# A change to a kernel

A Trainium2 kernel in raw Bass. Each change is traced through the code before it is run; then its result is given, and at the end why.

## The inputs

The reference program's inputs, by name, type and shape:

~~~text
x: float32 [8, 256, 256]
ctx_2048: float32 [8, 256, 512]
itok_Bx1_68_817: int32 [8, 1]
mask_BxS2_fk1: float32 [8, 256]
mask_BxS2_ik0: int32 [8, 256]
mask_BxS2_if0: int32 [8, 256]
L0_attn_wq_w: float32 [256, 256]
L0_attn_wk_w: float32 [256, 256]
L0_attn_wv_w: float32 [256, 256]
L0_attn_q_norm_w: float32 [256]
L0_attn_k_norm_w: float32 [256]
L0_attn_alpha_w: float32 [1, 16384]
L0_attn_theta_w: float32 [1, 16384]
L0_attn_eta_w: float32 [1, 16384]
L0_attn_mem_w0: float32 [512, 256]
L0_attn_mem_w1: float32 [256, 512]
L0_attn_mem_ln_w: float32 [256]
L0_xattn_W_src: float32 [512, 512]
L0_xattn_b_src: float32 [512]
L0_xattn_W_tgt: float32 [256, 256]
L0_xattn_b_tgt: float32 [256]
L0_xattn_W_out: float32 [256, 512]
L0_xattn_b_out: float32 [256]
L0_ffn_Wg: float32 [8, 256, 256]
L0_ffn_Wu: float32 [8, 256, 256]
L0_ffn_Wd: float32 [8, 256, 256]
L0_ffn_Wr: float32 [256, 8]
L0_ffn_temperature: float32 [1]
L1_attn_W_toP: float32 [256, 128]
L1_attn_W_U: float32 [256, 128, 4]
L1_attn_W_F: float32 [256, 128]
L1_attn_W_V: float32 [128, 4]
L1_attn_W_lam: float32 [128, 64]
L1_attn_B_mat: float32 [128, 64]
L1_attn_C_mat: float32 [64, 128]
L1_attn_W_fromP: float32 [128, 256]
L1_xattn_b: float32 [256]
L1_ffn_router_w: float32 [32, 256]
L1_ffn_router_bias: float32 [32]
L1_ffn_gate_w: float32 [32, 128, 256]
L1_ffn_up_w: float32 [32, 128, 256]
L1_ffn_down_w: float32 [32, 256, 128]
L1_ffn_sgate_w: float32 [512, 256]
L1_ffn_sup_w: float32 [512, 256]
L1_ffn_sdown_w: float32 [256, 512]
L2_attn_Wq: float32 [256, 256]
L2_attn_Wk: float32 [256, 256]
L2_attn_Wv: float32 [256, 256]
L2_attn_Wo: float32 [256, 256]
L2_attn_ln_w: float32 [256]
L2_attn_ln_b: float32 [256]
L2_xattn_b: float32 [1]
L2_ffn_w_gate: int32 [768, 256]
L2_ffn_w_up: int32 [768, 256]
L2_ffn_w_down: int32 [256, 768]
L3_attn_Wq: float32 [256, 256]
L3_attn_bq: float32 [256]
L3_attn_Wk: float32 [256, 256]
L3_attn_bk: float32 [256]
L3_attn_Wv: float32 [256, 256]
L3_attn_bv: float32 [256]
L3_attn_Wo: float32 [256, 256]
L3_attn_bo: float32 [256]
L3_attn_Wq_lsr: float32 [16, 16, 32]
L3_attn_Wk_lsr: float32 [16, 16, 32]
L3_xattn_W_in: float32 [256, 256]
L3_xattn_b_in: float32 [256]
L3_xattn_g_res: float32 [256]
L3_xattn_g_init: float32 [512]
L3_ffn_w1: float32 [256, 1024]
L3_ffn_b1: float32 [1024]
L3_ffn_w2: float32 [1024, 256]
L3_ffn_b2: float32 [256]
~~~

## The kernel

This version passes the check below. Parts that the changes do not touch are left out, as marked.

~~~python
import math
from contextlib import ExitStack
import numpy as np
import concourse.bass as bass
from concourse import mybir
F32 = mybir.dt.float32
I32 = mybir.dt.int32
ALU = mybir.AluOpType
ACT = mybir.ActivationFunctionType
AX = mybir.AxisListType
P = 128
B, S, D = 8, 256, 256
N = B * S
NT = N // P
NG = 4
GT = N // NG
NEG = -1.0e30
PHASES = tuple(range(12))
# ... lines 19 to 35 left out
STATE = [("w0T", 1024), ("w1", 1024), ("w1T", 1024), ("ln", 256)]
def total(cols):
    return sum(c for _, c in cols)
class Engine:
    def __init__(self, sem):
        self.sem, self.n, self.items, self.seen = sem, 0, [], {}
    def wait(self, *after):
        for t in after:
# ... lines 44 to 49 left out
            if self.seen.get(sem.name, 0) < v:
                self.seen[sem.name] = v
                self.items.append((None, sem, v))
    def __call__(self, fn, *after, inc=True):
# ... lines 54 to 56 left out
        self.items.append((fn, self.sem if inc else None, 1))
        return (self.sem, self.n) if inc else None
    def now(self):
        return (self.sem, self.n) if self.n else None
    def play(self, eng):
        for fn, sem, v in self.items:
            if fn is None:
                eng.wait_ge(sem, v)
            else:
                ins = fn(eng)
                if sem is not None:
# ... lines 68 to 73 left out
        self.ap, self.free, self.done = ap, None, None
class Ring:
    def __init__(self, aps):
        self.slots, self.i = [a if isinstance(a, Slot) else Slot(a) for a in aps], 0
    def take(self):
        s = self.slots[self.i % len(self.slots)]
        self.i += 1
        return s
def program(nc, a, out):
    with ExitStack() as ctx:
# ... lines 84 to 87 left out
        V, A, G, T, SP = (Engine(sem(n)) for n in ("s_dve", "s_act", "s_pool", "s_pe", "s_sp"))
        banks = [Slot(ctx.enter_context(nc.psum_tensor(f"ps{i}", [P, 512], F32))[:, :]) for i in range(8)]
        X = sb("X", NT * D)[:, :].rearrange("p (t d) -> p t d", d=D)
        XN = sb("XN", NT * D)[:, :].rearrange("p (t d) -> p t d", d=D)
        XT = sb("XT", 2 * N)[:, :].rearrange("p (k n) -> p k n", k=2)
        RING = sb("RING", 16 * 768)
        WA = [sb("WA0", 4608), sb("WA1", 4608)]
        CST = sb("CST", total(MISC))
        SML = sb("SML", 1024)
        SCRN = 14848
        SCR = sb("SCR", SCRN)
# ... lines 99 to 104 left out
        C = carve(CST, MISC)
        ident, ones = C["ident"], C["ones"]
        def scratch(start=0):
            at = [start]
            def get(cols):
                at[0] += cols
                assert at[0] <= SCRN, at[0]
                return SCR[:, at[0] - cols:at[0]]
# ... lines 113 to 118 left out
        def dma(flow, dst, src, *after):
            flow.n += 16
            SP.wait(*after)
            SP.items.append((lambda e: e.dma_start(dst, src), flow.sem, 16))
# ... lines 123 to 125 left out
        def group(ps, pairs, *after, inc=True):
            for i, (l, r) in enumerate(pairs):
                t = mm(ps, l, r, i == 0, i == len(pairs) - 1, *(after if i == 0 else ()),
                       inc=inc and i == len(pairs) - 1)
            return t
        def tr(ps, src, *after, inc=False):
            return T(lambda e: e.transpose(ps, src, ident), *after, inc=inc)
        def tt(q, o, i0, i1, op, *after):
            return q(lambda e: e.tensor_tensor(o, i0, i1, op), *after)
        def ts(q, o, i0, s1, s2, op0, op1, *after):
            if op1 is None:
                return q(lambda e: e.tensor_scalar(o, i0, s1, None, op0), *after)
            return q(lambda e: e.tensor_scalar(o, i0, s1, s2, op0, op1), *after)
        def stt(o, i0, s, i1, op0, op1, *after):
            return V(lambda e: e.scalar_tensor_tensor(o, i0, s, i1, op0, op1), *after)
        def ttr(o, i0, i1, scale, init, op0, op1, acc, *after):
            return V(lambda e: e.tensor_tensor_reduce(out=o, in0=i0, in1=i1, scale=scale, scalar=init, op0=op0,
                                                      op1=op1, accum_out=acc), *after)
        def act(o, i, f, *after, bias=0.0, scale=1.0, acc=None):
            if acc is None:
                return A(lambda e: e.activation(o, i, f, bias=bias, scale=scale), *after)
            return A(lambda e: e.activation(o, i, f, bias=bias, scale=scale, accum_out=acc), *after)
        def cp(q, o, i, *after):
            if q is A:
                return A(lambda e: e.activation(o, i, ACT.Copy), *after)
            return q(lambda e: e.tensor_copy(o, i), *after)
# ... lines 152 to 155 left out
        def inv_root(o, i, scale, eps, *after):
            n = o.shape[1]
            t = ts(G, o, i, scale, eps, ALU.mult, ALU.add, *after)
            return tt(G, o, o, C["mhalf"][:, 0:n], ALU.pow, t)
        def bc(ap, n):
            return ap.unsqueeze(2).to_broadcast([P, ap.shape[1], n])
        def rows(ap, n):
            return ap.unsqueeze(1).to_broadcast([P, n, ap.shape[1]])
# ... lines 164 to 174 left out
        def load_weights(p, *after):
            if p > 11 or p not in PHASES:
                return
            W[p] = carve(WA[p % 2], WCOLS[p])
            n = total(WCOLS[p])
            if n:
                dst = WA[p % 2][:, 0:n]
                w_tok[p] = dma(f_w[p], dst.bitcast(I32) if p == 8 else dst, a[f"w{p}"], *after)
            else:
                w_tok[p] = None
# ... lines 185 to 188 left out
        sml = SML[:, 160:1024]
# ... lines 190 to 194 left out
        class Norm:
# ... lines 196 to 200 left out
            def scale(self, g):
# ... lines 202 to 215 left out
            def __getitem__(self, g):
                self.scale(g)
                self.flip(g)
                return self.tx[g]
        class Store:
            def ready(self, g, *after):
                dma(f_o, out[:, 4 * g:4 * g + 4, :], X[:, 4 * g:4 * g + 4, :], *after)
            def scale(self, g):
                pass
            tick = lambda self: None
        ring_now, now, nxt = [None], [None], [None]
        def begin(ring):
            ring_now[0] = ring
            return now[0], now[0].tn
        def tick():
            now[0].tick()
            nxt[0].tick()
        def final(g, *after):
            if g == NG - 1:
                if isinstance(nxt[0], Norm):
                    for i in range(NG - 1):
                        nxt[0][i]
                barrier_tok[0] = barrier()
            nxt[0].ready(g, *after)
            if g == NG - 1:
                nxt[0].scale(g)
        barrier_tok = [None]
        def turn_tiles(src, g, ring, *after):
            done = []
            for k in range(2):
                b = ring.take()
                for i in range(4):
                    t = tr(b.ap[:, i * P:(i + 1) * P], src[:, 4 * g + i, k * P:(k + 1) * P], b.free, *after, inc=i == 3)
                b.free = evac(XT[:, k, g * GT:(g + 1) * GT], b.ap, t)
                done.append(b.free)
            return done
        def tok(t):
            return slice(t * P, (t + 1) * P)
        def psum(*which):
            return Ring([banks[i] for i in which])
        def l0_attn(w, tw):
            R = psum(*range(8))
            tx, tn = begin(R)
            kv = RING[:, 0:8192].rearrange("p (i c) -> p i c", c=512)
            kT = RING[:, 8192:12288].rearrange("p (k n) -> p k n", k=2)
            get = scratch()
            st = carve(get(total(STATE)), STATE)
            t_st = dma(f_d[0], SCR[:, 0:total(STATE)], a["state"])
            w0T = st["w0T"].rearrange("p (k n) -> p k n", k=2)
            w1 = st["w1"].rearrange("p (k n) -> p k n", k=2)
            w1T = st["w1T"].rearrange("p (m n) -> p m n", m=4)
            ln = st["ln"]
            sp = get(1024 + 1024 + 256)
# ... lines 269 to 291 stand in the diff
            for c in range(4):
# ... lines 293 to 299 stand in the diff
            th, be, et, gs = (sml[:, o:o + 16] for o in (48, 64, 80, 96))
            u1 = act(th, b.ap[:, 0:16], ACT.Sigmoid, t)
            th_t = ts(V, th, th, 0.01 * 2.0 / (512 * 256), None, ALU.mult, None, u1)
            u2 = red(gs[:, 0:4], b.ap[:, 64:96].rearrange("p (c b) -> p c b", b=8), ALU.add, t)
            u3 = red(gs[:, 4:8], b.ap[:, 128:160].rearrange("p (c b) -> p c b", b=8), ALU.add, t)
# ... lines 305 to 343 stand in the diff
            DD = get(1024).rearrange("p (j n) -> p j n", j=4)
            DN = get(1024).rearrange("p (j n) -> p j n", j=4)
# ... lines 346 to 400 stand in the diff
                    for j in range(4):
# ... lines 402 to 431 stand in the diff
                b.free = u = cp(V, nrm[:, 1:2], b.ap[:, 0:1], t)
                u = G(lambda e: e.tensor_tensor(nrm[:, 1:2], nrm[:, 1:2], nhalf, ALU.pow), u, t_half)
# ... lines 434 to 504 stand in the diff
            SM = Ring([get(512).rearrange("p (q k) -> p q k", q=2) for _ in range(4)])
            PB = Ring([get(512).rearrange("p (q k) -> p q k", q=2) for _ in range(4)])
            PT = Ring([get(512).rearrange("p (k q) -> p k q", k=2) for _ in range(3)])
            MX = Ring([sml[:, 4 * i:4 * i + 4] for i in range(6)])
            RW = Ring([sml[:, 32 + 32 * i:32 + 32 * i + 2 * nh] for i in range(2)])
            RC = Ring([sml[:, 96 + 32 * i:96 + 32 * i + 2 * nh] for i in range(2)])
            items = [(b, h) for b in range(B) for h in range(nh)]
            per = 128 // dk
            hm = C["m16"] if dk == 16 else C["m32"]
            pend, rowsum, outs, qm = {}, {}, {}, {}
            kn = [P, 2 * P] if causal else [2 * P, 2 * P]
            preps = {0: prep(0)}
            posts = []
            def finish(g):
                for _ in g:
                    pass
            def mask_q(b, h):
                if h == 0:
                    finish(preps[b])
                src, tq = q_of(b, h)
                d = QM.take()
                qm[(b, h)] = (d, ts(G, d.ap, src, hm[:, h % per:h % per + 1], qscale, ALU.mult, ALU.mult, d.free, tq))
            def scores(b, h):
# ... lines 528 to 530 left out
                d, tq = qm.pop((b, h))
                kk, tk = k_of(b, h)
                for q in range(2):
                    t = mm(s.ap[:, q * 256:q * 256 + kn[q]], d.ap[:, tok(q)], kk[:, 0:kn[q]], True, True, s.free, tq, tk,
                           inc=q == 1)
# ... lines 536 to 538 left out
                for q in range(2):
                    ma, tm = mask_of(b, q)
                    u = ttr(sm.ap[:, q, 0:kn[q]], src[:, q, 0:kn[q]], ma, 1.0, -3.0e38, ALU.add, ALU.max,
                            m.ap[:, q:q + 1], t, m.free, sm.free, tm)
                s.free = u
                u = ts(V, m.ap[:, 2:4], m.ap[:, 0:2], -scale, None, ALU.mult, None, u)
                pb = PB.take()
                for q in range(2):
                    u2 = act(pb.ap[:, q, 0:kn[q]], sm.ap[:, q, 0:kn[q]], ACT.Exp, u, pb.free, rw.free,
                             bias=m.ap[:, 2 + q:3 + q], scale=scale, acc=rw.ap[:, 2 * h + q:2 * h + q + 1])
                m.free = sm.free = rw.done = u2
                pend[(b, h)] = (pb, u2)
            def turn(b, h):
                pb, u = pend[(b, h)]
                r = RT.take()
                pt = PT.take()
                last = [(k, q) for k in range(2) for q in range(2) if k * P < kn[q]]
                for k, q in last:
                    t = tr(r.ap[:, k * 256 + q * P:k * 256 + (q + 1) * P], pb.ap[:, q, tok(k)], r.free, u,
# ... lines 558 to 565 stand in the diff
                pend[(b, h)] = (pt, v)
            def value(b, h):
                pt, u = pend.pop((b, h))
                if h == 0:
                    outs[b] = RO.take()
                o = outs[b]
                va, tv = v_of(b, h)
                c = h * dh // 32
                dst = o.ap[32 * (c % 4):32 * (c % 4) + 32, c // 4 * 256:c // 4 * 256 + 256]
                first, end = h * dh % 32 == 0, (h + 1) * dh % 32 == 0
                steps = [(0, 0), (1, P if causal else 0)]
                if end and not first:
                    steps.reverse()
                for i, (k, q0) in enumerate(steps):
                    t = mm(dst[:, q0:256], va[k], pt.ap[:, k, q0:256], first and i == 0, end and i == 1, o.free, u, tv,
                           inc=i == 1)
                pt.free = t
                if h == nh - 1:
                    rw, rc = rowsum[b], RC.take()
                    rw.free = v = V(lambda e: e.reciprocal(rc.ap, rw.ap), rc.free, rw.done)
# ... lines 586 to 592 stand in the diff
                    mask_q(*items[n + 2])
                if 0 <= n - 2 < len(items):
                    turn(*items[n - 2])
                for g in posts[:]:
                    if next(g, "end") == "end":
# ... lines 598 to 605 stand in the diff
                        if h == 4:
                            preps[b + 1] = prep(b + 1)
                        next(preps[b + 1], None)
            for g in posts:
                finish(g)
            group_end()
        ended = []
        def group_end():
            while ended:
                b, u = ended.pop(0)
                if b % 2:
                    final(b // 2, u)
        def unturn(o, rc, nh, OTs, OB, R, fr, t, v):
            dh = 256 // nh
            o.free = u = evac(OTs.rearrange("p k s -> p (k s)"), o.ap, t, fr.get("ots"))
            yield
            r = R.take()
            for q in range(2):
                for k in range(2):
                    t = tr(r.ap[:, q * 256 + k * P:q * 256 + (k + 1) * P], OTs[:, k, tok(q)], r.free, u, inc=k + q == 2)
            fr["ots"] = t
            r.free = rc.free = fr["scaled"] = tt(
                V, OB.rearrange("p q (h d) -> p q h d", d=dh), r.ap.rearrange("p (q h d) -> p q h d", q=2, d=dh),
                rc.ap.rearrange("p (h q) -> p q h", q=2).unsqueeze(3).to_broadcast([P, 2, nh, dh]), ALU.mult, t, v, fr.get("ob"))
        def project(OB, OT, R, fr):
            r = R.take()
            for k in range(2):
                for q in range(2):
                    t = tr(r.ap[:, k * 256 + q * P:k * 256 + (q + 1) * P], OB[:, q, tok(k)], r.free, fr["scaled"],
                           inc=k + q == 2)
            fr["ob"] = t
            r.free = fr["turned"] = evac(OT.rearrange("p k s -> p (k s)"), r.ap, t, fr.get("ot"))
        def by_two(get, n, cols, inner):
            return Ring([get(cols).rearrange("p (k s) -> p k s", k=inner) for _ in range(n)])
        def l0_xattn(w, tw):
            R = psum(6, 7)
            get = scratch()
            tx, tn = begin(R)
            mrow, amask = RING[:, 8192:10240], RING[:, 10240:12288]
            mcol = sml[:, 160:176]
            t_m = dma(f_d[0], mrow, a["fk1_row"])
            t_m = dma(f_d[0], mcol, a["fk1_col"])
            t_am = ts(V, amask, mrow, 0.0, NEG, ALU.is_equal, ALU.mult, t_m)
# ... lines 649 to 652 left out
            KB, QB, VB = (by_two(get, 2, 512, 2) for _ in range(3))
            OB, OT, OTs = (get(512).rearrange("p (k s) -> p k s", k=2) for _ in range(3))
            ld, cur, fr = {}, {}, {}
# ... lines 656 to 660 left out
            def prep(b):
# ... lines 662 to 664 left out
                sl = slice(b * 256, (b + 1) * 256)
# ... lines 666 to 700 left out
            def post(b, o, rc, t, v):
# ... lines 702 to 708 left out
                xx = X[:, 2 * b:2 * b + 2, :]
# ... lines 710 to 716 left out
                xx = xx.rearrange("p t d -> p (t d)")
# ... lines 718 to 721 left out
        def ctx_attention(w, tw, nh):
            R = psum(6, 7)
            get = scratch()
            tx, tn = begin(R)
# ... lines 726 to 789 left out
        def units(items, weight, tx, get, nh, t0=None, relu=None, lag=1, hb=2, bg=None, last=False, start=None):
            RG, RU, RD = psum(0, 1), psum(2, 3), psum(4, 5, 6, 7)
# ... lines 792 to 1072 left out
        def l2_attn(w, tw):
# ... lines 1074 to 1111 left out
            def batch(b_, i):
# ... lines 1113 to 1115 left out
                QK = parts["qk"].rearrange("p (q c n) -> p q c n", q=2, c=2)
                QR = wk[0].ap[:, 1024:2048].rearrange("p (q c n) -> p q c n", q=2, c=2)
                QKT = parts["qkt"].rearrange("p (c k s) -> p c k s", c=2, k=2)
                VB, PB, PT, OB, OT = (parts[n].rearrange("p (k s) -> p k s", k=2) for n in ("v", "p", "pt", "o", "ot"))
# ... lines 1120 to 1230 left out
        def l3_attn(w, tw):
# ... lines 1232 to 1236 left out
            F = by_two(get, 2, 512, 2)
# ... lines 1238 to 1290 left out
            def post(b, o, rc, t, v):
# ... lines 1292 to 1298 left out
                xx = X[:, 2 * b:2 * b + 2, :]
# ... lines 1300 to 1305 left out
                xx = xx.rearrange("p t d -> p (t d)")
# ... lines 1307 to 1311 left out
        def l3_xattn(w, tw):
# ... lines 1313 to 1318 left out
            _, tn = begin(R)
            junk = Ring([get(512) for _ in range(2)])
            ss1, r1, ss2, r2 = (sml[:, o:o + 16] for o in (0, 16, 32, 48))
            tx = []
            for g in range(NG):
# ... lines 1324 to 1327 left out
                for i in range(4 * g, 4 * g + 4):
                    u2 = stt(XN[:, i, :], XN[:, i, :], r1[:, i:i + 1], w["gres"], ALU.mult, ALU.mult, u, tw)
# ... lines 1330 to 1340 left out
            lf, be = sml[:, 64:80], sml[:, 80:112].rearrange("p (b h s) -> p b h s", h=2, s=2)
# ... lines 1342 to 1360 left out
            for b_ in range(B):
                for h in range(2):
                    v = ts(V, OH[:, h, :], iota, be[:, b_, h, 0:1], None, ALU.is_equal, None, u, prev)
                    v = stt(OH[:, h, :], iota, be[:, b_, h, 1:2], OH[:, h, :], ALU.is_equal, ALU.add, v)
                b = R.take()
                t = group(b.ap[:, 0:256], [(ones, OH[:, h, :]) for h in range(2)], b.free, v)
                b.free = v = ts(V, CN, b.ap[:, 0:256], 1.0, None, ALU.min, None, t)
                v = V(lambda e: e.tensor_tensor_scan(PL, onesrow, CN, -1.0, ALU.mult, ALU.add), v, t_onesrow)
                v = ts(V, PL, PL, 0.0, 255.0, ALU.max, ALU.min, v)
                for h in range(2):
                    v2 = ts(V, SEL[:, h, :], PL, C["pcol"][:, h:h + 1], None, ALU.is_equal, None, v, prev)
                b = R.take()
                for h in range(2):
                    t = group(b.ap[:, h * 256:(h + 1) * 256],
                              [(lt[:, i, tok(h)], CX[:, 2 * b_ + i, 0:256]) for i in range(2)], b.free, t_u, tw)
                b.free = v3 = cp(A, DP.rearrange("p h d -> p (h d)"), b.ap, t, prev)
                b = R.take()
                for h in range(2):
                    t = group(b.ap[:, h * 256:(h + 1) * 256],
                              [(SEL[:, i, tok(h)], DP[:, i, :]) for i in range(2)]
                              + [(XT[:, k, tok(2 * b_ + h)], win[:, k, :]) for k in range(2)], b.free, v2, v3, tx)
                ub = tt(G, X[:, 2 * b_:2 * b_ + 2, :], X[:, 2 * b_:2 * b_ + 2, :], rows(w["bin"], 2), ALU.add, tn[-1], tw)
                xx = X[:, 2 * b_:2 * b_ + 2, :].rearrange("p t d -> p (t d)")
                b.free = v = tt(V, xx, xx, b.ap, ALU.add, t, ub)
                prev = [T.now()]
                tick()
                if b_ % 2:
                    final(b_ // 2, v)
        def l3_ffn(w, tw):
            R = psum(*range(8))
            get = scratch()
            tx, tn = begin(R)
            w1 = w["w1"].rearrange("p (k n) -> p k n", k=2)
            w2 = w["w2"].rearrange("p (m n) -> p m n", m=8)
            for g in range(NG):
                ub = tt(G, X[:, 4 * g:4 * g + 4, :], X[:, 4 * g:4 * g + 4, :], rows(w["b2"], 4), ALU.add, tn[-1], tw)
            units([(lambda k, m: w1[:, k, tok(m)], None, lambda m: w2[:, m, :], tw, None, None)], None, tx, get, 8, t0=ub,
                  relu=w["b1"], last=True)
        t_x = [dma(f_x, X, a["x"]), dma(f_c, CST[:, :], a["cst"])]
        for q in (V, A, G, T):
            q.wait(t_x)
        nhalf, onesrow = sml[:, 863:864], SML[:, 1024 - 2 - 256:1024 - 2]
        t_half = V(lambda e: e.memset(nhalf, 0.5))
        t_onesrow = V(lambda e: e.memset(onesrow, 1.0))
        layers = [l0_attn, l0_xattn, l0_ffn, l1_attn, ctx_attention, l1_ffn, l2_attn, ctx_attention, l2_ffn, l3_attn,
                  l3_xattn, l3_ffn]
        load_weights(PHASES[0])
        nxt[0] = Norm(PHASES[0] not in (6, 10))
        ring_now[0] = psum(*range(8))
        for g in range(NG):
            final(g)
        for n, p in enumerate(PHASES):
# ... lines 1413 to 1419 stand in the diff
            if p == 2:
                load_l0_experts(range(8) if n == 0 else range(5, 8), t)
            if p == 3 or (p in (4, 5) and n == 0):
                load_l1_experts(t)
            if p == 4:
                layers[p](W[p], w_tok[p], 16)
            elif p == 7:
                layers[p](W[p], w_tok[p], 8)
            else:
                layers[p](W[p], w_tok[p])
        SP.wait((f_o.sem, f_o.n))
        block = ctx.enter_context(nc.Block())
        @block.sync
        def _(e):
            SP.play(e)
        @block.vector
        def _(e):
            V.play(e)
        @block.scalar
        def _(e):
            A.play(e)
        @block.gpsimd
        def _(e):
            G.play(e)
        @block.tensor
        def _(e):
            T.play(e)
def constants():
    p = np.arange(P)
    c = {
        "ident": np.eye(P),
        "ones": np.ones((P, P)),
# ... lines 1452 to 1479 left out
def kernel(**inputs):
# ... lines 1481 to 1551 left out
    got = r.results[0]["out_0"]
    return np.ascontiguousarray(got.transpose(1, 0, 2)).reshape(B, S, D)
~~~

## The check

Each version is built for the chip and then run in the instruction-level simulator with its race detector on. The run must end, and the outputs must be finite and agree with the reference within bounds. A version can fail by a data race, a semaphore race, a deadlock, NaN or inf, wrong values, a read of memory that it has not written, or a refusal by the build. The simulator fills memory that was never written with NaN and refuses most reads of bytes that still belong to an earlier tile. The race detector takes semaphore waits and drains, with what follows from them, as order. Queue order serves between TensorE's matmuls and transposes, except in the row-tile case below; on another engine it does not order a compute instruction's write after an earlier compute instruction's read, whatever the distance. It also counts as data races, when nothing orders them, two engines on one PSUM bank and 32-partition quadrant, reads included; two matmuls from different row tiles of one tiling mode into one bank and quadrant; and two Pool instructions in which different Q7 cores both read or both write the same 16 partitions, the cores being counted from each operand's start partition. A wait on an engine's compute instruction covers its earlier compute instructions. Most reads of SBUF or PSUM bytes last written under another tensor's name are refused, padding included.

## Change 1, to the kernel above

~~~diff
--- before.py
+++ after.py
@@ -269,23 +269,90 @@
             s0 = sp[:, 0:1024].rearrange("p (k n) -> p k n", k=2)
             s1 = sp[:, 1024:2048].rearrange("p (k n) -> p k n", k=2)
             sl = sp[:, 2048:2304]
-            tz = V(lambda e: e.memset(sp, 0.0))
+            tz = G(lambda e: e.memset(sp, 0.0))
             wv3 = {n: w[n].rearrange("p (k n) -> p k n", k=2) for n in ("wq", "wk", "wv")}
-            sgh = get(4096)
-            XC = sgh.rearrange("p (k n) -> p k n", k=2)
+            XC = WA[1][:, 0:4096].rearrange("p (k n) -> p k n", k=2)
             txc = []
             for g in range(NG):
                 for k in range(2):
-                    txc.append(cp(G, XC[:, k, :].rearrange("p (c b s) -> p b c s", b=B, c=4)[:, 2 * g:2 * g + 2, :, :],
+                    txc.append(cp((G, V, A)[(2 * g + k) % 3],
+                                  XC[:, k, :].rearrange("p (c b s) -> p b c s", b=B, c=4)[:, 2 * g:2 * g + 2, :, :],
                                   XT[:, k, g * GT:(g + 1) * GT].rearrange("p (b c s) -> p b c s", b=2, c=4), tx[g]))
             pp = sml[:, 0:48].rearrange("p (w t) -> p w t", w=3)
             junk = Ring([get(512) for _ in range(2)])
+            sgr = Ring([get(512) for _ in range(2)])
+            ssk, rk = sml[:, 112:128], sml[:, 128:144]
             gw = w["gw"].rearrange("p (w d) -> p w d", w=3)
-            for t in range(NT):
+            tp = [None]
+            def gate_sums(t):
                 for k in range(3):
                     j = junk.take()
-                    j.free = tp = ttr(j.ap[:, 0:256], XN[:, t, :], gw[:, k, :], 1.0, 0.0, ALU.mult, ALU.add,
-                                      pp[:, k, t:t + 1], tn[t], tw, j.free)
+                    j.free = tp[0] = ttr(j.ap[:, 0:256], XN[:, t, :], gw[:, k, :], 1.0, 0.0, ALU.mult, ALU.add,
+                                         pp[:, k, t:t + 1], tn[t], tw, j.free)
+            def gated(b, dst, t, *after):
+                s = sgr.take()
+                n = dst.shape[-1]
+                u = act(s.ap[:, 0:n], b.ap[:, 0:n], ACT.Sigmoid, t, s.free)
+                s.free = b.free = u = tt(V, dst, s.ap[:, 0:n], b.ap[:, 0:n], ALU.mult, u, *after)
+                return u
+            tk, tkT, read_xc = [[] for _ in range(4)], [[] for _ in range(4)], []
+            def keys(c, R):
+                for j in range(4):
+                    i = 4 * c + j
+                    b = R.take()
+                    lh = [XC[:, k, tok(i)] for k in range(2)]
+                    group(b.ap[:, 0:256], [(lh[k], wv3["wk"][:, k, :]) for k in range(2)], b.free, txc, tw, inc=False)
+                    t = group(b.ap[:, 256:512], [(lh[k], wv3["wv"][:, k, :]) for k in range(2)])
+                    read_xc[:] = [t]
+                    s = sgr.take()
+                    u = act(s.ap, b.ap, ACT.Sigmoid, t, s.free)
+                    yield
+                    s.free = b.free = u = tt(V, kv[:, i, :], s.ap, b.ap, ALU.mult, u)
+                    jk = junk.take()
+                    jk.free = u = act(jk.ap[:, 0:256], kv[:, i, 0:256], ACT.Square, u, jk.free, acc=ssk[:, i:i + 1])
+                u = inv_root(rk[:, 4 * c:4 * c + 4], ssk[:, 4 * c:4 * c + 4], 1.0 / 256, 1e-6, u)
+                for j in range(4):
+                    i = 4 * c + j
+                    t = stt(kv[:, i, 0:256], kv[:, i, 0:256], rk[:, i:i + 1], w["kn"], ALU.mult, ALU.mult, u)
+                yield
+                for k in range(2):
+                    b = R.take()
+                    for j in range(4):
+                        v = tr(b.ap[:, tok(j)], kv[:, 4 * c + j, tok(k)], b.free, t, inc=j == 3)
+                    b.free = cp(A, kT[:, k, c * 512:(c + 1) * 512], b.ap, v)
+                    tkT[c].append(b.free)
+                tk[c].append(tt(G, kv[:, 4 * c:4 * c + 4, 256:512], kv[:, 4 * c:4 * c + 4, 0:256],
+                                kv[:, 4 * c:4 * c + 4, 256:512], ALU.subtract, t))
+            Qb = RING[:, 0:4096].rearrange("p (t d) -> p t d", d=D)
+            QT = kT
+            tq, tqT = {}, {}
+            chunk_end = {}
+            def queries(g, R):
+                for t_ in range(4 * g, 4 * g + 4):
+                    b = R.take()
+                    t = group(b.ap[:, 0:256], [(XT[:, k, tok(t_)], wv3["wq"][:, k, :]) for k in range(2)], b.free)
+                    s = sgr.take()
+                    u = act(s.ap[:, 0:256], b.ap[:, 0:256], ACT.Sigmoid, t, s.free)
+                    yield
+                    s.free = b.free = u = tt(V, Qb[:, t_, :], s.ap[:, 0:256], b.ap[:, 0:256], ALU.mult, u, chunk_end[1])
+                    q = junk.take()
+                    q.free = u = act(q.ap[:, 0:256], Qb[:, t_, :], ACT.Square, u, q.free, acc=ssk[:, t_:t_ + 1])
+                u = inv_root(rk[:, 4 * g:4 * g + 4], ssk[:, 4 * g:4 * g + 4], 1.0 / 256, 1e-6, u)
+                for t_ in range(4 * g, 4 * g + 4):
+                    tq[g] = stt(Qb[:, t_, :], Qb[:, t_, :], rk[:, t_:t_ + 1], w["qn"], ALU.mult, ALU.mult, u)
+                yield
+                tqT[g] = []
+                for k in range(2):
+                    b = R.take()
+                    for j in range(4):
+                        t = tr(b.ap[:, tok(j)], Qb[:, 4 * g + j, tok(k)], b.free, tq[g], inc=j == 3)
+                    b.free = cp(A, QT[:, k, g * GT:(g + 1) * GT], b.ap, t, chunk_end[g])
+                    tqT[g].append(b.free)
+            n = 0
+            for _ in keys(0, R):
+                for t in range(4 * n, min(4 * n + 4, NT)):
+                    gate_sums(t)
+                n += 1
             pv = pp.rearrange("p w (j e h) -> p w j e h", e=2, h=2)
             pb = pp.rearrange("p w (b h) -> p w b h", h=2)
             b = R.take()
@@ -293,7 +360,7 @@
                 half = C["half0"] if c % 2 == 0 else C["half1"]
                 for e in range(2):
                     mm(b.ap[64 * e:64 * e + 64, 4 * c:4 * c + 4], half[:, 0:64], pv[:, 1, :, e, c // 2], True, True,
-                       tp, b.free)
+                       tp[0], b.free)
                 for k in (0, 2):
                     o = 64 + 32 * k + 8 * c
                     t = mm(b.ap[:, o:o + 8], half, pb[:, k, :, c // 2], True, True, inc=True)
@@ -305,39 +372,9 @@
             b.free = [u1, u2, u3]
             be_t = act(be[:, 0:4], gs[:, 0:4], ACT.Sigmoid, u2, scale=-1.0 / B)
             et_t = act(et[:, 0:4], gs[:, 4:8], ACT.Sigmoid, u3, scale=1.0 / B)
-            ssk, rk = sml[:, 112:128], sml[:, 128:144]
-            sgr = Ring([get(512) for _ in range(2)])
-            def gated(b, dst, t):
-                s = sgr.take()
-                u = act(s.ap, b.ap, ACT.Sigmoid, t, s.free)
-                s.free = b.free = u = tt(V, dst, s.ap, b.ap, ALU.mult, u)
-                return u
-            tk, tkT = [], []
-            for c in range(4):
-                for j in range(4):
-                    i = 4 * c + j
-                    b = R.take()
-                    lh = [XC[:, k, tok(i)] for k in range(2)]
-                    group(b.ap[:, 0:256], [(lh[k], wv3["wk"][:, k, :]) for k in range(2)], b.free, txc, tw, inc=False)
-                    t_prev = t = group(b.ap[:, 256:512], [(lh[k], wv3["wv"][:, k, :]) for k in range(2)])
-                    u = gated(b, kv[:, i, :], t)
-                    jk = junk.take()
-                    jk.free = u = act(jk.ap[:, 0:256], kv[:, i, 0:256], ACT.Square, u, jk.free, acc=ssk[:, i:i + 1])
-                u = inv_root(rk[:, 4 * c:4 * c + 4], ssk[:, 4 * c:4 * c + 4], 1.0 / 256, 1e-6, u)
-                for j in range(4):
-                    i = 4 * c + j
-                    t = stt(kv[:, i, 0:256], kv[:, i, 0:256], rk[:, i:i + 1], w["kn"], ALU.mult, ALU.mult, u)
-                for k in range(2):
-                    b = R.take()
-                    for j in range(4):
-                        v = tr(b.ap[:, tok(j)], kv[:, 4 * c + j, tok(k)], b.free, t, inc=j == 3)
-                    b.free = cp(A, kT[:, k, c * 512:(c + 1) * 512], b.ap, v)
-                    tkT.append(b.free)
-                tk.append(tt(G, kv[:, 4 * c:4 * c + 4, 256:512], kv[:, 4 * c:4 * c + 4, 0:256],
-                             kv[:, 4 * c:4 * c + 4, 256:512], ALU.subtract, t))
+            sgh = get(4096)
             SG = sgh[:, 0:2048].rearrange("p (j n) -> p j n", j=4)
             H = sgh[:, 2048:4096].rearrange("p (j n) -> p j n", j=4)
-            t_prev = [t_prev, tp, T.now()]
             HT = XN[:, 0:8, :].rearrange("p t d -> p (t d)").rearrange("p (m n) -> p m n", m=4)
             XF = XN[:, 8:16, :].rearrange("p t d -> p (t d)")
             YN, DY = (XF[:, o:o + 1024].rearrange("p (j n) -> p j n", j=4) for o in (0, 1024))
@@ -346,55 +383,82 @@
             DYT = get(1024).rearrange("p (k n) -> p k n", k=2)
             ssy, ry, sj = sml[:, 144:148], sml[:, 148:152], sml[:, 152:156]
             g5, nrm = sml[:, 156:161], sml[:, 164:168]
-            t_state = [t_st, tz]
+            R, RG = psum(5, 6, 7), psum(0, 1, 2, 3, 4)
+            t_prev = [tp[0], T.now()]
+            t_w0, t_w1, t_ln = [t_st], [t_st], [t_st]
+            flip_w1 = False
             for c in range(4):
                 base = 4 * c
+                fill = keys(c + 1, R) if c < 3 else queries(0, R)
                 td, hd = [], []
                 for j in range(4):
                     b = R.take()
                     t = group(b.ap, [(kT[:, k, c * 512 + j * P:c * 512 + j * P + P], w0T[:, k, :]) for k in range(2)],
-                              b.free, t_state, tkT)
+                              b.free, t_w0, tkT[c])
                     u = act(SG[:, j, :], b.ap, ACT.Sigmoid, t, t_prev)
                     h = b.free = tt(V, H[:, j, :], SG[:, j, :], b.ap, ALU.mult, u, t_prev)
                     hd.append(h)
-                    q = junk.take()
-                    s = stt(q.ap, SG[:, j, :], 1.0, H[:, j, :], ALU.subtract, ALU.mult, h, q.free)
-                    q.free = s = tt(V, SG[:, j, :], SG[:, j, :], q.ap, ALU.subtract, s)
-                    td.append(s)
                 tH = []
                 for m in range(4):
                     b = R.take()
                     t = group(b.ap, [(w0T[:, k, tok(m)], kT[:, k, c * 512:(c + 1) * 512]) for k in range(2)], b.free)
-                    tH.append(gated(b, HT[:, m, :], t))
+                    tH.append(gated(b, HT[:, m, :], t, t_prev))
+                if flip_w1:
+                    t_w1T = []
+                    for h in range(2):
+                        b = R.take()
+                        for m in range(2):
+                            for k in range(2):
+                                t = tr(b.ap[:, (2 * m + k) * P:(2 * m + k + 1) * P], w1[:, k, tok(2 * h + m)],
+                                       b.free, t_w1, inc=m + k == 2)
+                        b.free = cp(A, w1T[:, 2 * h:2 * h + 2, :].rearrange("p m n -> p (m n)"), b.ap, t)
+                        t_w1T.append(b.free)
+                else:
+                    t_w1T = [t_st]
+                flip_w1 = True
                 ty = []
                 for jj in range(2):
-                    b = R.take()
+                    b = RG.take()
                     for j in (2 * jj, 2 * jj + 1):
                         o = b.ap[:, 256 * (j % 2):256 * (j % 2) + 256]
-                        t = group(o, [(HT[:, m, tok(j)], w1T[:, m, :]) for m in range(4)], b.free, tH)
+                        t = group(o, [(HT[:, m, tok(j)], w1T[:, m, :]) for m in range(4)], b.free, tH, t_w1T)
                     for j in (2 * jj, 2 * jj + 1):
                         o = b.ap[:, 256 * (j % 2):256 * (j % 2) + 256]
                         q = junk.take()
                         q.free = u = act(q.ap[:, 0:256], o, ACT.Square, t, q.free, acc=ssy[:, j:j + 1])
                     u = inv_root(ry[:, 2 * jj:2 * jj + 2], ssy[:, 2 * jj:2 * jj + 2], 1.0 / 256, 1e-6, u)
-                    fr = []
+                    ty.append((b, u))
+                    next(fill, None)
+                for j in range(4):
+                    q = junk.take()
+                    s = stt(q.ap, SG[:, j, :], 1.0, H[:, j, :], ALU.subtract, ALU.mult, hd[j], q.free)
+                    q.free = s = tt(V, SG[:, j, :], SG[:, j, :], q.ap, ALU.subtract, s)
+                    td.append(s)
+                tdy = []
+                for jj in range(2):
+                    b, u = ty[jj]
                     for j in (2 * jj, 2 * jj + 1):
                         o = b.ap[:, 256 * (j % 2):256 * (j % 2) + 256]
-                        fr.append(ts(V, YN[:, j, :], o, ry[:, j:j + 1], None, ALU.mult, None, u, t_prev))
-                    b.free = fr[-1]
-                    ty = fr[-1]
-                u = tt(V, DD, YN, rows(ln, 4), ALU.mult, ty, t_prev)
-                u = tt(V, DD, DD, kv[:, base:base + 4, 256:512], ALU.add, u, tk[c])
-                tdy = []
+                        b.free = u4 = ts(V, YN[:, j, :], o, ry[:, j:j + 1], None, ALU.mult, None, u, t_prev)
+                    sl2 = slice(2 * jj, 2 * jj + 2)
+                    u = tt(V, DD[:, sl2, :], YN[:, sl2, :], rows(ln, 2), ALU.mult, u4, t_prev, t_ln)
+                    u = tt(V, DD[:, sl2, :], DD[:, sl2, :], kv[:, base + 2 * jj:base + 2 * jj + 2, 256:512], ALU.add, u,
+                           tk[c])
+                    js = (2 * jj, 2 * jj + 1)
+                    for j in js:
+                        u1 = stt(DN[:, j, :], DD[:, j, :], th[:, base + j:base + j + 1], ln, ALU.mult, ALU.mult, u, th_t,
+                                 t_prev)
+                    for j in js:
+                        q = junk.take()
+                        q.free = u3 = ttr(q.ap[:, 0:256], DN[:, j, :], YN[:, j, :], -1.0 / 256, 0.0, ALU.mult, ALU.add,
+                                          sj[:, j:j + 1], u1, q.free)
+                    for j in js:
+                        u4 = stt(DN[:, j, :], YN[:, j, :], sj[:, j:j + 1], DN[:, j, :], ALU.mult, ALU.add, u3)
+                    for j in js:
+                        tdy.append(ts(V, DY[:, j, :], DN[:, j, :], ry[:, j:j + 1], None, ALU.mult, None, u4))
                 for j in range(4):
-                    i = base + j
-                    u1 = stt(DN[:, j, :], DD[:, j, :], th[:, i:i + 1], ln, ALU.mult, ALU.mult, u, th_t, t_prev)
-                    u2 = stt(DD[:, j, :], DD[:, j, :], th[:, i:i + 1], YN[:, j, :], ALU.mult, ALU.mult, u1)
-                    q = junk.take()
-                    q.free = u3 = ttr(q.ap[:, 0:256], DN[:, j, :], YN[:, j, :], -1.0 / 256, 0.0, ALU.mult, ALU.add,
-                                      sj[:, j:j + 1], u2, q.free)
-                    u4 = stt(DN[:, j, :], YN[:, j, :], sj[:, j:j + 1], DN[:, j, :], ALU.mult, ALU.add, u3)
-                    tdy.append(ts(V, DY[:, j, :], DN[:, j, :], ry[:, j:j + 1], None, ALU.mult, None, u4))
+                    ud = stt(DD[:, j, :], DD[:, j, :], th[:, base + j:base + j + 1], YN[:, j, :], ALU.mult, ALU.mult,
+                             tdy[-1])
                 tT = []
                 for k in range(2):
                     b = R.take()
@@ -402,30 +466,35 @@
                         t = tr(b.ap[:, tok(j)], DY[:, j, tok(k)], b.free, tdy[j], inc=j == 3)
                     b.free = cp(A, DYT[:, k, :], b.ap, t)
                     tT.append(b.free)
-                ta = []
-                for j in range(4):
-                    b = R.take()
-                    t = group(b.ap, [(DYT[:, k, tok(j)], w1[:, k, :]) for k in range(2)], b.free, tT)
-                    b.free = tt(V, SG[:, j, :], SG[:, j, :], b.ap, ALU.mult, t, td[j])
-                    ta.append(b.free)
-                bl = R.take()
-                tl = group(bl.ap[:, 0:256], [(ones, DD[:, j, :]) for j in range(4)], bl.free, tdy)
-                q = junk.take()
-                q.free = act(q.ap[:, 0:256], bl.ap[:, 0:256], ACT.Square, tl, q.free, scale=1.0 / math.sqrt(128.0),
-                             acc=g5[:, 4:5])
                 b1, b0 = [], []
                 for k in range(2):
-                    b = R.take()
+                    b = RG.take()
                     t = group(b.ap, [(DY[:, j, tok(k)], H[:, j, :]) for j in range(4)], b.free, tdy, hd)
                     q = junk.take()
                     q.free = act(q.ap, b.ap, ACT.Square, t, q.free, acc=g5[:, k:k + 1])
                     b1.append(b)
+                ta = []
+                for j in range(4):
+                    b = R.take()
+                    t = group(b.ap, [(DYT[:, k, tok(j)], w1[:, k, :]) for k in range(2)], b.free, tT, t_w1)
+                    b.free = tt(V, SG[:, j, :], SG[:, j, :], b.ap, ALU.mult, t, td[j])
+                    ta.append(b.free)
+                bl = RG.take()
+                tl = group(bl.ap[:, 0:256], [(ones, DD[:, j, :]) for j in range(4)], bl.free, ud)
+                q = junk.take()
+                q.free = act(q.ap[:, 0:256], bl.ap[:, 0:256], ACT.Square, tl, q.free, scale=1.0 / math.sqrt(128.0),
+                             acc=g5[:, 4:5])
                 for k in range(2):
-                    b = R.take()
+                    b = RG.take()
                     t = group(b.ap, [(kv[:, base + j, tok(k)], SG[:, j, :]) for j in range(4)], b.free, ta)
                     q = junk.take()
                     q.free = ug = act(q.ap, b.ap, ACT.Square, t, q.free, acc=g5[:, 2 + k:3 + k])
                     b0.append(b)
+                t_prev = chunk_end[c] = [V.now(), A.now(), T.now()]
+                for sv in (s0, s1, sl):
+                    us = ts(V, sv, sv, et[:, c:c + 1], None, ALU.mult, None, et_t, be_t, tz, V.now())
+                next(fill, None)
+                next(fill, None)
                 u = red(nrm[:, 0:1], g5, ALU.add, ug)
                 b = R.take()
                 t = mm(b.ap[:, 0:1], ones, nrm[:, 0:1], True, True, u, b.free, inc=True)
@@ -434,71 +503,80 @@
                 u = ts(V, nrm[:, 2:3], nrm[:, 1:2], 1e-6, None, ALU.add, None, u)
                 u = V(lambda e: e.reciprocal(nrm[:, 2:3], nrm[:, 2:3]), u)
                 uc = ts(V, nrm[:, 3:4], nrm[:, 2:3], 1.0, -1.0, ALU.min, ALU.mult, u)
-                t_state = []
-                for sv, mem, bk in ((s1, w1, b1), (s0, w0T, b0), (sl, ln, [bl])):
-                    u0 = ts(V, sv, sv, et[:, c:c + 1], None, ALU.mult, None, et_t, be_t, tz)
+                got = []
+                for sv, mem, bk in ((s0, w0T, b0), (s1, w1, b1), (sl, ln, [bl])):
+                    us_, um_ = [], []
                     for k, b in enumerate(bk):
-                        s_, m_, g_ = (sl, ln, b.ap[:, 0:256]) if sv is sl else (sv[:, k, :], mem[:, k, :], b.ap)
-                        b.free = u = stt(s_, g_, nrm[:, 3:4], s_, ALU.mult, ALU.add, u0, uc)
-                        t_state.append(stt(m_, m_, be[:, c:c + 1], s_, ALU.mult, ALU.add, u))
-                    if mem is w1:
-                        for h in range(2):
-                            b = R.take()
-                            for m in range(2):
-                                for k in range(2):
-                                    t = tr(b.ap[:, (2 * m + k) * P:(2 * m + k + 1) * P], w1[:, k, tok(2 * h + m)],
-                                           b.free, t_state, inc=m + k == 2)
-                            b.free = cp(A, w1T[:, 2 * h:2 * h + 2, :].rearrange("p m n -> p (m n)"), b.ap, t)
-                            t_state.append(b.free)
-                t_prev = [V.now(), A.now(), T.now()]
-            Q = kv[:, :, 0:256]
-            Qb = RING[:, 0:4096].rearrange("p (t d) -> p t d", d=D)
-            HT = RING[:, 4096:6144].rearrange("p (m n) -> p m n", m=4)
-            QT = kT
-            ssq, rq = ssk, rk
-            t_prev = t_end = [V.now(), A.now(), G.now(), T.now()]
-            for g in range(NG):
-                for t_ in range(4 * g, 4 * g + 4):
-                    b = R.take()
-                    t = group(b.ap[:, 0:256], [(XT[:, k, tok(t_)], wv3["wq"][:, k, :]) for k in range(2)], b.free)
-                    s = sgr.take()
-                    u = act(s.ap[:, 0:256], b.ap[:, 0:256], ACT.Sigmoid, t, s.free)
-                    s.free = b.free = u = tt(V, Qb[:, t_, :], s.ap[:, 0:256], b.ap[:, 0:256], ALU.mult, u, t_end)
-                    q = junk.take()
-                    q.free = u = act(q.ap[:, 0:256], Qb[:, t_, :], ACT.Square, u, q.free, acc=ssq[:, t_:t_ + 1])
-                u = inv_root(rq[:, 4 * g:4 * g + 4], ssq[:, 4 * g:4 * g + 4], 1.0 / 256, 1e-6, u)
-                for t_ in range(4 * g, 4 * g + 4):
-                    tq = stt(Qb[:, t_, :], Qb[:, t_, :], rq[:, t_:t_ + 1], w["qn"], ALU.mult, ALU.mult, u)
-                tT = []
-                for k in range(2):
-                    b = R.take()
-                    for j in range(4):
-                        t = tr(b.ap[:, tok(j)], Qb[:, 4 * g + j, tok(k)], b.free, tq, inc=j == 3)
-                    b.free = cp(A, QT[:, k, g * GT:(g + 1) * GT], b.ap, t, t_end)
-                    tT.append(b.free)
-                ux = tt(G, X[:, 4 * g:4 * g + 4, :], X[:, 4 * g:4 * g + 4, :], Qb[:, 4 * g:4 * g + 4, :], ALU.add, tq)
+                        s_, g_ = (sl, b.ap[:, 0:256]) if sv is sl else (sv[:, k, :], b.ap)
+                        b.free = u = stt(s_, g_, nrm[:, 3:4], s_, ALU.mult, ALU.add, us, uc)
+                        us_.append(u)
+                    for k, b in enumerate(bk):
+                        s_, m_ = (sl, ln) if sv is sl else (sv[:, k, :], mem[:, k, :])
+                        um_.append(stt(m_, m_, be[:, c:c + 1], s_, ALU.mult, ALU.add, us_[k]))
+                    got.append(um_)
+                t_w0, t_w1, t_ln = got
+                for _ in fill:
+                    pass
+                if c == 2:
+                    load_weights(1, read_xc)
+            R = psum(*range(8))
+            t_w1T = []
+            for h in range(2):
+                b = R.take()
+                for m in range(2):
+                    for k in range(2):
+                        t = tr(b.ap[:, (2 * m + k) * P:(2 * m + k + 1) * P], w1[:, k, tok(2 * h + m)],
+                               b.free, t_w1, inc=m + k == 2)
+                b.free = cp(A, w1T[:, 2 * h:2 * h + 2, :].rearrange("p m n -> p (m n)"), b.ap, t)
+                t_w1T.append(b.free)
+            t_prev = [V.now(), A.now(), G.now(), T.now()]
+            HTs = Ring([RING[:, 4096 + 2048 * i:6144 + 2048 * i].rearrange("p (m n) -> p m n", m=4) for i in range(2)])
+            for s in HTs.slots:
+                s.free = t_prev
+            held = {}
+            def hidden(g):
+                ht = HTs.take()
                 tH = []
                 for m in range(4):
                     b = R.take()
                     t = group(b.ap, [(w0T[:, k, tok(m)], QT[:, k, g * GT:(g + 1) * GT]) for k in range(2)],
-                              b.free, tT, t_state)
-                    s = sgr.take()
-                    u = act(s.ap, b.ap, ACT.Sigmoid, t, s.free)
-                    s.free = b.free = u = tt(V, HT[:, m, :], s.ap, b.ap, ALU.mult, u, t_prev)
-                    tH.append(u)
-                for j in range(4):
+                              b.free, tqT[g], t_w0)
+                    tH.append(gated(b, ht.ap[:, m, :], t, ht.free))
+                held[g] = (ht, tH)
+            for g in range(NG):
+                if g == 0:
+                    hidden(0)
+                xg = X[:, 4 * g:4 * g + 4, :]
+                ux = tt(G, xg, xg, Qb[:, 4 * g:4 * g + 4, :], ALU.add, tq[g])
+                if g + 1 < NG:
+                    for _ in queries(g + 1, R):
+                        pass
+                    hidden(g + 1)
+                ht, tH = held.pop(g)
+                pairs = []
+                for jj in range(2):
                     b = R.take()
-                    o = b.ap[:, 0:256]
-                    t = group(o, [(HT[:, m, tok(j)], w1T[:, m, :]) for m in range(4)], b.free, tH)
-                    if j == 3:
-                        t_prev = t
-                    q = junk.take()
-                    q.free = u = act(q.ap[:, 0:256], o, ACT.Square, t, q.free, acc=ssy[:, j:j + 1])
-                    u = inv_root(ry[:, j:j + 1], ssy[:, j:j + 1], 1.0 / 256, 1e-6, u)
-                    b.free = u = stt(DN[:, j, :], o, ry[:, j:j + 1], ln, ALU.mult, ALU.mult, u)
-                    u = tt(V, X[:, 4 * g + j, :], X[:, 4 * g + j, :], DN[:, j, :], ALU.add, u, ux)
+                    for j in (2 * jj, 2 * jj + 1):
+                        o = b.ap[:, 256 * (j % 2):256 * (j % 2) + 256]
+                        t = group(o, [(ht.ap[:, m, tok(j)], w1T[:, m, :]) for m in range(4)], b.free, tH, t_w1T)
+                    for j in (2 * jj, 2 * jj + 1):
+                        o = b.ap[:, 256 * (j % 2):256 * (j % 2) + 256]
+                        q = junk.take()
+                        q.free = u = act(q.ap[:, 0:256], o, ACT.Square, t, q.free, acc=ssy[:, j:j + 1])
+                    u = inv_root(ry[:, 2 * jj:2 * jj + 2], ssy[:, 2 * jj:2 * jj + 2], 1.0 / 256, 1e-6, u)
+                    pairs.append((b, u))
+                ht.free = t
+                ends = []
+                for jj in range(2):
+                    b, u = pairs[jj]
+                    for j in (2 * jj, 2 * jj + 1):
+                        o = b.ap[:, 256 * (j % 2):256 * (j % 2) + 256]
+                        b.free = u2 = stt(DN[:, j, :], o, ry[:, j:j + 1], ln, ALU.mult, ALU.mult, u, t_ln, t_prev, ends)
+                    xx = X[:, 4 * g + 2 * jj:4 * g + 2 * jj + 2, :]
+                    ends.append(tt(V, xx, xx, DN[:, 2 * jj:2 * jj + 2, :], ALU.add, u2, ux))
+                t_prev = ends
                 tick()
-                final(g, u)
+                final(g, ends)
         def attend(get, nh, dk, dh, prep, q_of, k_of, v_of, mask_of, qscale, scale, post, causal=False):
             RS, RT, RO = psum(0, 1), psum(2, 3), psum(4, 5)
             QM = Ring([get(256) for _ in range(4)])
@@ -558,8 +636,9 @@
                            inc=(k, q) == last[-1])
                 pb.free = t
                 if causal:
-                    v = [cp(V, pt.ap[:, 0, :], r.ap[:, 0:256], t, pt.free),
-                         cp(V, pt.ap[:, 1, P:256], r.ap[:, 384:512], t)]
+                    q = A if h % 2 else V
+                    v = [cp(q, pt.ap[:, 0, :], r.ap[:, 0:256], t, pt.free),
+                         cp(q, pt.ap[:, 1, P:256], r.ap[:, 384:512], t)]
                 else:
                     v = [evac(pt.ap.rearrange("p k q -> p (k q)"), r.ap, t, pt.free)]
                 r.free = v
@@ -586,7 +665,7 @@
                     posts.append(post(b, o, rc, t, v))
             for n in range(2):
                 mask_q(*items[n])
-            for n in range(len(items) + 3):
+            for n in range(len(items) + 4):
                 if n < len(items):
                     scores(*items[n])
                 if n + 2 < len(items):
@@ -598,8 +677,8 @@
                         posts.remove(g)
                 group_end()
                 tick()
-                if 0 <= n - 3 < len(items):
-                    value(*items[n - 3])
+                if 0 <= n - 4 < len(items):
+                    value(*items[n - 4])
                 if n < len(items):
                     b, h = items[n]
                     if b + 1 < B and h >= 4:
@@ -1413,7 +1492,7 @@
             t = barrier_tok[0]
             now[0] = nxt[0]
             nxt[0] = Norm(PHASES[n + 1] not in (6, 10)) if n + 1 < len(PHASES) else Store()
-            if n + 1 < len(PHASES):
+            if n + 1 < len(PHASES) and p != 0:
                 load_weights(PHASES[n + 1], t)
             if p == 1:
                 load_l0_experts(range(5), t)
~~~

### Trace

1. Inventory, in the diff's order.
   - `sp` memset moves from V to G.
   - `XC` moves from SCR to `WA[1]`, written by G, V and A.
   - `keys`, `queries` and `gate_sums` appear. The first two are generators with `yield`, sharing the rings `sgr`, `junk` and `R`.
   - `sgh` is taken later.
   - In the chunk loop, `R` becomes banks 5, 6, 7 and `RG` banks 0 to 4. `fill` is stepped inside it.
   - State updates are split into `t_w0`, `t_w1`, `t_ln`. `load_weights(1, read_xc)` comes at c = 2.
   - The query tail uses `HTs`, `hidden`, `pairs` and `ends`.
   - `attend` alternates the causal copy engine, and `value` lags by 4. The main loop skips the load for p = 0.

2. Does G have order for `sp`? `tz` is waited in `us = ts(V, sv, ..., et_t, be_t, tz, V.now())`, before any other access of s0, s1 or sl. SBUF is legal for G. Closed.

3. Who writes WA1 before `keys` reads it? Six of the eight copies go to V and A, the rest follow on G by the `% 3` rule, and all tokens enter `txc`, which the first `group` waits on. Columns 0:4096 fit in 4608. The new weight DMA waits `read_xc`, the T token of tile 15, because `for _ in fill` has drained `keys(3)` at c = 2. T had waited `txc`, so the writers are covered too. `W[1]` and `w_tok[1]` are set before phase 1 needs them.

4. Scratch columns: 3328 + 2304 = 5632; junk gives 6656; sgr 7680; sgh 11776; DD and DN 13824; DYT 14848. `SCRN` is 14848 and the assert is `<=`. It fits exactly.

5. Is an `sgr` slot held across a `yield` taken by `gated`? `keys` takes s, writes it on A, yields, and sets `s.free` only on resumption. The `gated` calls of chunk c stand before the first `next(fill, None)`, and fill is drained before the next chunk. Between steps nobody else takes from `sgr`. Closed.

6. The same question for the PSUM bank. `keys` does `b = R.take()`, two groups, a Sigmoid, then `yield`. Only afterwards does `s.free = b.free = u = tt(V, kv[:, i, :], s.ap, b.ap, ALU.mult, u)` read the bank. It receives the same ring object `R`, three banks. Step 1 (jj = 0): j = 0 is issued and held. Step 2 (jj = 1): between them only `RG.take()` ran, so j = 0 is read intact. Then j = 1 takes bank X and is held with its old `free`.

7. What takes from `R` before step 3? `tT` takes two (`b = R.take()` per k) and `ta` takes four. Six takes on a ring of three: Y, Z, X, Y, Z, X. The held bank X is taken at `ta` j = 0 and again at j = 3. Each writes `b.ap` in full, 512 columns, with `DYT` times `w1`. The stale `b.free` knows nothing of the pending read, since that read has not been emitted.

8. Does this show as a race? The matmul of `ta` j = 0 waits `tT`, copies on A issued after the held Sigmoid. A wait on an A instruction covers its earlier ones, so that Sigmoid read is ordered. V waits each `t` before reading X. When the generator resumes, its `tt` stands on V after the j = 3 product read that waited the last matmul. The read is therefore ordered, of finite, written, wrong data.

9. At c = 0 the wrong tile is kv 5, then 9 and 13. Those feed only state updates, which are scaled by `th` of at most 0.01·2/131072, so the error there might be small.

10. At c = 3 fill is `queries(0, R)`. Step 1 issues t_ = 0. Step 2 finishes it, issues t_ = 1 into X, applies Sigmoid and yields. The same six takes follow. Step 3 executes `tt(V, Qb[:, t_, :], s.ap[:, 0:256], b.ap[:, 0:256], ALU.mult, ...)` with X holding the backward product of `ta` j = 3 in place of the query projection. Tile 1 of Qb is wrong, it is normalised by `rk`, and `ux = tt(G, xg, xg, Qb[...], ALU.add, tq[g])` adds it to X directly. `QT` is made from it as well. This is no small error: 128 tokens lose their query.

11. After steps 3 and 4 only one `R.take()` (the norm) precedes the drain. The held bank and that one are different slots, so t_ = 3 is intact. In the tail `queries` is drained without interruption. The damage is one tile per chunk.

12. Does Qb overwrite live kv? Tiles 0 to 15 cover RING 0:4096, kv 0 to 7, the chunks 0 and 1; `chunk_end[1]` is waited. QT waits `chunk_end[g]`. `HTs` at 4096:8192 wait `t_prev` of all four engines. In-order.

13. Tail: at g = 3, A rewrites `ssy` and G rewrites `ry` with no `hidden` or `queries` takes after g = 2. Is the g = 2 read of `ry` by V ordered before? The printed waits (`tH`, `b.free`, `q.free`) predate it. `tick()` and `final(g, ends)` may put an A wait on `ends` between; the bodies of `Norm.ready` and `tick` are left out. It stays a possible race, undecided by printed lines. For g = 0 to 1 and 1 to 2, ten takes on eight banks make T wait the earlier `stt`, which closes them.

14. `attend`: `PT` has three slots. turn(n-2) reuses the slot of item n-5, whose value ran at the end of the previous iteration. `prep(b + 1)` starts at h = 4, after value of the last head of b - 1 at h = 3. Both hold. A and V may both read PSUM for the causal copy, and each waits `t`.

15. Weighing: the bank held across the `yield` is overwritten on every schedule, with ordered accesses and finite data, and reaches X through tile 1 of the queries. The `ssy`/`ry` race is only possible and probably hidden by the unprinted norm work. The forecast is a finished run with finite but wrong outputs.

Verdict before the run: it gives wrong values (chance of passing: 6 in 100).

### Result

The version failed with a data race.

~~~text
RaceCondition: Single-core race (core 0)
WRITE(SML) without proper synchronization with prior op READ(SML) which is Pool instruction #73, but this WRITE is only synchronized with Pool instructions through #72.
Prior Instruction I-12113 :  PL TensorScalarPtr wait:S[s_act]>=199 out=[dt.float32@SML_set+308:[[1024, 128], [1, 2]]] in=[dt.float32@SML_set+304:[[1024, 128], [1, 2]], 0.00390625, 0.000001] op0=AluOpType.mult reverse0=False op1=AluOpType.add reverse1=False apply_transpose=False is_tensor_scalar_addr=False is_scalar_tensor_tensor=False is_tensor_tensor_scan=False negate_second_output=False  update:S[s_pool]++1
Current Instruction I-8779 : ACT Activation wait:S[s_act]>=200 out=[dt.float32@SCR_set+5632:[[14848, 128], [1, 256]], dt.float32@SML_set+304:[[1024, 128], [1, 1]]] in=[dt.float32@ps2_set:[[512, 128], [1, 256]], 0, 1, 0] func=ActivationFunctionType.Square  update:S[s_act]++1
~~~

## Trying a fix

Step 13: SML+304 is `ssy`, SML+308 is `ry`. The tail's g = 3 Square on ps2 waits `q.free` (s_act 200) and overwrites what Pool #73 read. Waiting `t_prev` supplies Vector, hence Pool, order. Steps 6 to 10's bank held across `yield` needs its product emitted first.

~~~diff
--- before.py
+++ after.py
@@ -307,6 +307,6 @@
                     s = sgr.take()
                     u = act(s.ap, b.ap, ACT.Sigmoid, t, s.free)
+                    s.free = b.free = u = tt(V, kv[:, i, :], s.ap, b.ap, ALU.mult, u)
                     yield
-                    s.free = b.free = u = tt(V, kv[:, i, :], s.ap, b.ap, ALU.mult, u)
                     jk = junk.take()
                     jk.free = u = act(jk.ap[:, 0:256], kv[:, i, 0:256], ACT.Square, u, jk.free, acc=ssk[:, i:i + 1])
@@ -334,6 +334,6 @@
                     s = sgr.take()
                     u = act(s.ap[:, 0:256], b.ap[:, 0:256], ACT.Sigmoid, t, s.free)
+                    s.free = b.free = u = tt(V, Qb[:, t_, :], s.ap[:, 0:256], b.ap[:, 0:256], ALU.mult, u, chunk_end[1])
                     yield
-                    s.free = b.free = u = tt(V, Qb[:, t_, :], s.ap[:, 0:256], b.ap[:, 0:256], ALU.mult, u, chunk_end[1])
                     q = junk.take()
                     q.free = u = act(q.ap[:, 0:256], Qb[:, t_, :], ACT.Square, u, q.free, acc=ssk[:, t_:t_ + 1])
@@ -563,5 +563,5 @@
                         o = b.ap[:, 256 * (j % 2):256 * (j % 2) + 256]
                         q = junk.take()
-                        q.free = u = act(q.ap[:, 0:256], o, ACT.Square, t, q.free, acc=ssy[:, j:j + 1])
+                        q.free = u = act(q.ap[:, 0:256], o, ACT.Square, t, q.free, t_prev, acc=ssy[:, j:j + 1])
                     u = inv_root(ry[:, 2 * jj:2 * jj + 2], ssy[:, 2 * jj:2 * jj + 2], 1.0 / 256, 1e-6, u)
                     pairs.append((b, u))
~~~

`t_prev` holds the earlier group's `ends`; Vector waited the Pool result for those, so Square follows the reads of `ssy`, and Pool's next `ry` write follows Vector's reads. With the products before `yield`, `b.free` covers each bank before `ta` retakes it. Counts of takes, yields and columns stay the same, and every new wait names an already emitted instruction. The remaining risk is a later fault in `attend`, whose value lag changed beside left-out generators. Chance of passing: 80 in 100.

The patched version passed the check.

The reported race is gone and no other fault showed, so the added wait cures it; `attend`'s longer lag passed too. The patched version was not run on a chip. Both moved `yield` lines passed only in company, so neither is proven alone. Given up are the chance for g = 3's Squares to overlap g = 2's last additions, and the split between Sigmoid and product. Alternating `ssy` and `ry` columns by `g % 2` is another place to mend.

## Why change 1 failed

A ring's `free` orders a new use only behind uses already recorded in the retaken slots. In the old tail, ten takes on eight banks before each group's Squares made T wait on the previous group's `stt`, and so on the Pool work before it. At g = 3 the skipped prefetch removes those takes. The second fault follows the same rule: a read emitted after the bank is retaken cannot protect it.

The rule of the race comes from the message. A chip can be harmed: by the Trainium skill's architecture page, engines synchronize only through semaphores, so ScalarE may overwrite sums that Pool has not read.

The trace in hindsight. Step 13 stood at the place and left it open. It asked about V reading `ry`, while the reported pair is Pool reading `ssy` and A rewriting it through `acc=ssy[:, j:j + 1]`. Step 15 ranked the race as "possible" and "probably hidden" by norm work, an assumption without a printed wait. Listing the waits of the g = 3 Square, `t` and `q.free`, would have shown that no printed wait reaches Pool's read.

Steps 6 to 11 describe a second fault that holds on the printed code. Its wrong values were never shown by a run, because the race was reported first and the patched version mends both faults at once. A fault that leaves ordered, finite data is seen only in a run that reaches its outputs, so the unresolved race should have weighed more in step 15.

Step 3 also miscounts: `% 3` gives G three copies, V three and A two, so five go to V and A. All eight tokens are still in `txc`.

To carry over. When a software-pipelined loop reuses small statistic columns and its last trip skips the prefetch, list the waits of that trip's first write against the previous trip's reader on every engine. Order that came from recycling PSUM banks vanishes with the skipped takes.
